# A change to a kernel

A Trainium2 kernel in raw Bass. Each change is traced through the code before it is run; then its result is given, and at the end why.

## The inputs

From the reference program:

~~~python
kernel_name = 'mk_perceiver_d1_seqx_r2_d92c35'
~~~

The reference program's inputs, by name, type and shape:

~~~text
x: float32 [16, 64, 512]
ctx_1024: float32 [16, 1601, 512]
L0_xattn_wq: float32 [512, 512]
L0_xattn_bq: float32 [512]
L0_xattn_wk: float32 [512, 512]
L0_xattn_bk: float32 [512]
L0_xattn_wv: float32 [512, 512]
L0_xattn_bv: float32 [512]
L0_xattn_wo: float32 [512, 512]
L0_xattn_bo: float32 [512]
L0_attn_Wq: float32 [512, 1024]
L0_attn_Wkv: float32 [512, 2048]
L0_attn_Wo: float32 [1024, 512]
L0_attn_bo: float32 [512]
L0_ffn_router_w: float32 [512, 8]
L0_ffn_w0_kernel: float32 [8, 512, 2736]
L0_ffn_w1_kernel: float32 [8, 512, 2736]
L0_ffn_wo_kernel: float32 [8, 2736, 512]
~~~

## The kernel

This version passes the check below. Parts that the changes do not touch are left out, as marked.

~~~python
from contextlib import ExitStack
import concourse.bass as bass
from concourse import mybir
import numpy as np
P = 128
D = 512
KC = D // P
NQ = 64
H = 16
DH = D // H
NK = 1601
CH = 402
NC = 4
LAST = NK - (NC - 1) * CH
KT = -(-NK // P)
HW = 256
EPS = 1e-5
SCALE = DH ** -0.5
SH = 64
SI = H * SH
SSCALE = SH ** -0.5
E = 8
CAP = 32
ROWS = 256
FC = 22
F32 = mybir.dt.float32
F32R = mybir.dt.float32r
ALU = mybir.AluOpType
ACT = mybir.ActivationFunctionType
AX = mybir.AxisListType
def tile_rows(t):
# ... lines 32 to 99 stand in the diff
def cross_numbered(order, start, last=False):
    unit = hi = start
    for kind, n, i, ahead in order:
        if last and ahead:
            continue
        yield kind, n, i, ahead, unit, hi
        unit += kind in "KVtN"
        hi += kind in "KVt"
CROSS_UNITS = sum(item[0] in "KVtN" for item in cross_order())
CROSS_HIS = sum(item[0] in "KVt" for item in cross_order())
assert CROSS_UNITS % BANKS == 0
def cross_attention(nc, x, ctx, wq, bq, wk, bk, wv, bv, ident_in, sel_in, q_scr, o_scr, batches,
                    room, prefetch):
    rows = batches * NQ
    tiles = rows // P
    QN = min(512, rows)
    with ExitStack() as es:
        def sb(name, shape, dt=F32):
            return es.enter_context(nc.sbuf_tensor(name, shape, dt))
        def sem(name):
            return es.enter_context(nc.semaphore(name))
        cxh = room("xa_cxh", 0, [KC, NC * CH], F32R)
        cxl = room("xa_cxl", KC * NC * CH, [KC, NC * CH], F32R)
        wkh = room("xa_wkh", 2 * KC * NC * CH, [KC, D], F32R)
        raw = room("xa_raw", KC * (2 * NC * CH + D), [2, KC, CH], F32)
        wkl = sb("xa_wkl", [P, KC, D], F32R)
        wvh = sb("xa_wvh", [P, KC, D], F32R)
# ... lines 127 to 134 stand in the diff
        qraw = sb("xa_qraw", [P, 4, NQ])
        qbh = sb("xa_qbh", [P, 4, 2, P], F32R)
        qbl = sb("xa_qbl", [P, 4, 2, P], F32R)
        lnbuf = sb("xa_lnbuf", [P, 2048])
# ... lines 139 to 144 stand in the diff
        negmax = sb("xa_negmax", [P, 2])
        rowsum = sb("xa_rowsum", [P, 2, 8])
        total = sb("xa_total", [P, 8])
        inv = sb("xa_inv", [P, 8])
        diag = sb("xa_diag", [P, 8, NQ])
        outT = sb("xa_outT", [P, 4, NQ])
        outn = sb("xa_outn", [P, 4, NQ])
        stat = sb("xa_stat", [P, 2, 6])
        mv = sb("xa_mv", [P, 2, 2])
# ... lines 154 to 160 stand in the diff
        qst = lnbuf[:, :].rearrange("p (a n) -> p a n", a=4)
        sps = es.enter_context(nc.psum_tensor("xa_sps", [P, 4, 512], F32))
        work = es.enter_context(nc.psum_tensor("xa_work", [P, 3, 512], F32))
        ops = es.enter_context(nc.psum_tensor("xa_ops", [P, 512], F32))
        s_const = sem("xa_const")
        s_sel = sem("xa_sel_ready")
        s_wq = sem("xa_wq")
        s_wkv = [sem("xa_wk"), sem("xa_wv")]
        s_x = [sem("xa_x0"), sem("xa_x1")]
        s_raw = [sem("xa_raw0"), sem("xa_raw1")]
        s_qin = sem("xa_qin")
        s_qout = [sem(f"xa_qout{i}") for i in range(4)]
        s_oout = sem("xa_oout")
        s_zero = sem("xa_zero")
        s_whi = sem("xa_whi")
        s_wlo = sem("xa_wlo")
        s_ln = sem("xa_ln")
        s_var = sem("xa_var")
        s_std = sem("xa_std")
        s_xn = sem("xa_xn")
        s_xT = sem("xa_xT")
        s_xTc = sem("xa_xTc")
        s_bqs = sem("xa_bqs_ready")
        s_q = sem("xa_q")
        s_qs = sem("xa_qs")
        s_cxh = sem("xa_cxh_ready")
        s_cx = sem("xa_cx_ready")
        s_full = sem("xa_full")
        s_hi = sem("xa_hi")
        s_evac = sem("xa_evac")
        s_scores = sem("xa_scores")
        s_mx = sem("xa_mx_part")
        s_negmax = sem("xa_negmax_ready")
        s_exp = sem("xa_exp")
        s_pv = sem("xa_pv")
        s_out = sem("xa_out")
        s_tot = sem("xa_tot")
        s_diag = sem("xa_diag_ready")
        s_outr = sem("xa_outn_ready")
        s_qh = sem("xa_qh")
        s_qb = sem("xa_qb")
        QU = 4 * (rows // QN)
        CONSTS = 4 * 16
        prologue = list(cross_numbered(cross_prologue(tiles, QU), 0))
        def unit(b, u):
            return b * CROSS_UNITS + u
        def hi_part(b, h):
# ... lines 208 to 222 stand in the diff
            sp.sem_inc(s_oout, 16)
            for slot in s_qout:
                sp.wait_ge(slot, 16 * (QU // 4))
            sp.dma_start(qraw[:, :, :], q_scr[0, :, :, :]).then_inc(s_qin, 16)
            def batch(b, last):
                if not last:
                    for c in range(NC):
                        sp.wait_ge(s_cx, b * NC + c + 3)
                        chunk(b + 1, c)
                        if c == 1:
                            sp.wait_ge(s_qb, b + 1)
                            sp.dma_start(qraw[:, :, :], q_scr[b + 1, :, :, :]).then_inc(s_qin, 16)
                sp.wait_ge(s_outr, 2 * b + 2)
                sp.dma_start(o_scr[b, :, :, :], outn[:, :, :]).then_inc(s_oout, 16)
            if batches > 1:
                with sp.Fori(0, batches - 1) as b:
                    batch(b, False)
            v_end = max(u for kind, _, _, _, u, _ in cross_numbered(cross_order(), CROSS_PRO, last=True) if kind == "V")
            sp.wait_ge(s_full, unit(batches - 1, v_end) + 1)
            for dst, src, arrived in prefetch:
                sp.dma_start(dst, src).then_inc(arrived, 16)
            batch(batches - 1, True)
# ... lines 245 to 273 stand in the diff
                at_bank = u % BANKS
# ... lines 275 to 286 stand in the diff
                                         sps[:, 0:3, 0:CH], ACT.Exp, bias=negmax[:, n % 2:n % 2 + 1],
                                         accum_out=rowsum[:, 0, n:n + 1])
                    nc.scalar.activation(probs[:, n % 4, 3 * CH:NK], sps[:, 3, 0:LAST], ACT.Exp,
                                         bias=negmax[:, n % 2:n % 2 + 1],
                                         accum_out=rowsum[:, 1, n:n + 1]).then_inc(s_exp, 1)
                elif kind == "K":
                    act.wait_ge(s_full, unit(b, u) + 1)
                    nc.scalar.activation(kth[:, n % 2, at_keys(i)], work[:, at_bank, 0:CH],
                                         ACT.Identity, bias=bias[:, 1, n:n + 1]).then_inc(s_hi, 1)
                elif kind == "V":
                    m = tile_rows(i)
                    act.wait_ge(s_full, unit(b, u) + 1)
                    nc.scalar.activation(vh[0:m, i, :], work[0:m, at_bank, 0:HW], ACT.Copy).then_inc(s_hi, 1)
                elif kind == "t":
                    m, w = tile_rows(2 * i), 256 * min(2, KT - 2 * i)
                    tn = TU * n + i
                    act.wait_ge(s_pv, 4 * TU * b + tn + 1)
                    act.wait_ge(s_full, unit(b, u) + 1)
                    nc.scalar.activation(pth[0:m, tn % 2, 0:w], work[0:m, at_bank, 0:w], ACT.Copy).then_inc(s_hi, 1)
                elif kind == "O":
                    act.wait_ge(s_pv, 4 * TU * b + TU * (n + 1) + 2)
                    for r in range(4):
                        ins = nc.scalar.activation(outT[32 * r:32 * r + 32, n, :],
                                                   ops[32 * r:32 * r + 32, NQ * r:NQ * (r + 1)], ACT.Copy)
                    ins.then_inc(s_out, 1)
                elif kind == "W":
                    act.wait_ge(s_wkv[n], 16)
                    nc.scalar.activation((wkh, wvh)[n][:, :, :], wkv_raw[:, n, :, :], ACT.Copy).then_inc(s_whi, 1)
# ... lines 315 to 324 stand in the diff
                    if n >= 4:
                        act.wait_ge(s_qout[n % 4], 16 * (n // 4))
                    nc.scalar.activation(qst[:, n % 4, 0:QN], sps[:, n % 4, 0:QN], ACT.Identity,
                                         bias=bqs[:, n % 4:n % 4 + 1], scale=SCALE).then_inc(s_qs, 1)
            act.sem_inc(s_exp, 1)
            act.sem_inc(s_out, 1)
            act.wait_ge(s_const, CONSTS)
# ... lines 332 to 339 stand in the diff
                    for step in cross_numbered(cross_order(), CROSS_PRO):
                        item(b, *step)
            for step in cross_numbered(cross_order(), CROSS_PRO, last=True):
                item(batches - 1, *step)
        @block.vector
# ... lines 345 to 360 stand in the diff
                    nc.vector.tensor_reduce(mx[:, a, 0:1], sps[:, 0:3, 0:CH], AX.XY, ALU.max).then_inc(s_mx, 1)
                    nc.vector.tensor_reduce(mx[:, a, 1:2], sps[:, 3, 0:LAST], AX.X, ALU.max).then_inc(s_mx, 1)
                    dve.wait_ge(s_mx, 16 * (b + ahead) + 2 * n + 2)
                    nc.vector.tensor_scalar(negmax[:, a:a + 1], mx[:, a, 0:1], mx[:, a, 1:2], -1.0,
                                            ALU.max, ALU.mult).then_inc(s_negmax, 1)
                elif kind == "K":
                    dve.wait_ge(s_hi, hi_part(b, h) + 1)
                    nc.vector.scalar_tensor_tensor(ktl[:, n % 2, at_keys(i)], work[:, at_bank, 0:CH],
                                                   bias[:, 1, n:n + 1], kth[:, n % 2, at_keys(i)],
                                                   ALU.add, ALU.subtract).then_inc(s_evac, 1)
                elif kind == "V":
                    m = tile_rows(i)
                    dve.wait_ge(s_hi, hi_part(b, h) + 1)
                    nc.vector.tensor_tensor(vl[0:m, i, :], work[0:m, at_bank, 0:HW], vh[0:m, i, :],
                                            ALU.subtract).then_inc(s_evac, 1)
                elif kind == "t":
                    m, w = tile_rows(2 * i), 256 * min(2, KT - 2 * i)
                    a = (TU * n + i) % 2
                    dve.wait_ge(s_hi, hi_part(b, h) + 1)
                    nc.vector.tensor_tensor(ptl[0:m, a, 0:w], work[0:m, at_bank, 0:w], pth[0:m, a, 0:w],
                                            ALU.subtract).then_inc(s_evac, 1)
                elif kind == "D":
                    dve.wait_ge(s_exp, 8 * b + 9)
                    nc.vector.tensor_tensor(total[:, :], rowsum[:, 0, :], rowsum[:, 1, :], ALU.add).then_inc(s_tot, 1)
# ... lines 385 to 387 left out
                    nc.vector.tensor_tensor(diag[:, :, :], eye2[:, :].unsqueeze(1).to_broadcast([P, 8, NQ]),
                                            inv[:, :].unsqueeze(2).to_broadcast([P, 8, NQ]), ALU.mult)\
                      .then_inc(s_diag, 1)
                elif kind == "N":
                    at = (slice(None), slice(2 * n, 2 * n + 2), slice(None))
                    dve.wait_ge(s_oout, 16 * b + 16)
                    dve.wait_ge(s_out, 4 * b + 2 * n + 3)
                    dve.wait_ge(s_full, unit(b, u) + 1)
                    nc.vector.tensor_tensor(outn[at], outT[at],
                                            work[:, at_bank, 0:P].rearrange("p (g n) -> p g n", g=2),
                                            ALU.mult).then_inc(s_evac, 1)
                    dve.wait_ge(s_evac, unit(b, u) + 1)
                    nc.vector.tensor_tensor(outn[at], outn[at],
                                            bias[:, 2, 2 * n:2 * n + 2].unsqueeze(2).to_broadcast([P, 2, NQ]),
                                            ALU.add).then_inc(s_outr, 1)
                elif kind == "W":
                    dve.wait_ge(s_whi, n + 1)
                    nc.vector.tensor_tensor((wkl, wvl)[n][:, :, :], wkv_raw[:, n, :, :], (wkh, wvh)[n][:, :, :],
                                            ALU.subtract).then_inc(s_wlo, 1)
                elif kind == "T":
                    a = n % 2
                    dve.wait_ge(s_x[a], 16 * (n // 2 + 1))
                    nc.vector.bn_stats(stat[:, a, :], xt[:, a, :]).then_inc(s_ln, 1)
                    dve.wait_ge(s_ln, 3 * n + 1)
                    nc.vector.bn_aggr(mv[:, a, :], stat[:, a, :]).then_inc(s_ln, 1)
                    dve.wait_ge(s_ln, 3 * n + 2)
                    nc.vector.tensor_scalar(rstd[:, a, :], mv[:, a, 1:2], EPS, None, ALU.add).then_inc(s_var, 1)
                    dve.wait_ge(s_std, n + 1)
                    nc.vector.reciprocal(rstd[:, a, :], rstd[:, a, :]).then_inc(s_ln, 1)
                    dve.wait_ge(s_ln, 3 * n + 3)
                    if n >= 2:
                        dve.wait_ge(s_xT, n - 1)
                    nc.vector.tensor_scalar(xn[:, a, :], xt[:, a, :], mv[:, a, 0:1], rstd[:, a, :],
                                            ALU.subtract, ALU.mult).then_inc(s_xn, 1)
            dve.wait_ge(s_const, CONSTS)
            for step in prologue:
                item(0, *step)
            dve.wait_ge(s_sel, 32)
            if batches > 1:
                with dve.Fori(0, batches - 1) as b:
                    for step in cross_numbered(cross_order(), CROSS_PRO):
                        item(b, *step)
            for step in cross_numbered(cross_order(), CROSS_PRO, last=True):
                item(batches - 1, *step)
        @block.tensor
        def _(pe):
            def product3(out, lh, ll, rh, rl, start, stop):
                nc.tensor.matmul(out, lh, rh, start=start, stop=False)
                nc.tensor.matmul(out, lh, rl, start=False, stop=False)
                return nc.tensor.matmul(out, ll, rh, start=False, stop=stop)
            def free_bank(b, u):
                if u >= BANKS:
                    pe.wait_ge(s_evac, unit(b, u) - BANKS + 1)
            def item(b, kind, n, i, ahead, u, h):
                at_bank = u % BANKS
                if kind == "S":
# ... lines 444 to 450 stand in the diff
                        ins = product3(sps[:, c, 0:CH], qbh[:, j, n % 2, :], qbl[:, j, n % 2, :],
                                       kth[at], ktl[at], True, True)
                    ins.then_inc(s_scores, 1)
                elif kind == "K":
                    free_bank(b, u)
                    pe.wait_ge(s_cx, NC * (b + ahead) + i + 1)
                    for k in range(KC):
                        w = (slice(None), k, slice(P * n, P * (n + 1)))
                        at = (slice(None), k, at_keys(i))
                        ins = product3(work[:, at_bank, 0:CH], wkh[w], wkl[w], cxh[at], cxl[at],
                                       k == 0, k == KC - 1)
                    ins.then_inc(s_full, 1)
                elif kind == "V":
                    m = tile_rows(i)
                    free_bank(b, u)
                    pe.wait_ge(s_cx, NC * (b + ahead) + tile_chunk(i) + 1)
                    for k in range(KC):
                        at = (slice(None), k, slice(P * i, P * i + m))
                        w = (slice(None), k, slice(HW * n, HW * (n + 1)))
                        ins = product3(work[0:m, at_bank, 0:HW], cxh[at], cxl[at], wvh[w], wvl[w],
                                       k == 0, k == KC - 1)
                    ins.then_inc(s_full, 1)
                elif kind == "t":
# ... lines 474 to 476 left out
                    for tt in range(min(2, KT - 2 * i)):
                        t = 2 * i + tt
                        m = tile_rows(t)
                        for pp in range(2):
                            at = 256 * tt + P * pp
                            ins = nc.tensor.transpose(work[0:m, at_bank, at:at + P],
                                                      probs[:, (2 * n + pp) % 4, P * t:P * t + m], ident[:, :])
                    ins.then_inc(s_full, 1)
                elif kind == "m":
                    pe.wait_ge(s_evac, unit(b, transposed[n, i]) + 1)
                    if i == 0:
                        pe.wait_ge(s_out, 4 * b + n + 1)
                    for tt in range(min(2, KT - 2 * i)):
                        t = 2 * i + tt
                        m = tile_rows(t)
                        v = (slice(0, m), t, slice(P * (n % 2), P * (n % 2 + 1)))
                        at = (slice(0, m), (TU * n + i) % 2, slice(256 * tt, 256 * (tt + 1)))
                        ins = product3(ops[:, 0:256], vh[v], vl[v], pth[at], ptl[at], t == 0, t == KT - 1)
                    ins.then_inc(s_pv, 1)
                elif kind == "N":
                    pe.wait_ge(s_diag, b + 1)
                    free_bank(b, u)
                    for pp in range(2):
                        ins = nc.tensor.matmul(work[:, at_bank, 0:P], sel[:, pp, :],
                                               diag[:, 4 * n + pp:4 * n + pp + 3:2, :],
                                               start=(pp == 0), stop=(pp == 1))
                    ins.then_inc(s_full, 1)
                elif kind == "W":
# ... lines 505 to 520 stand in the diff
                        ins = nc.tensor.matmul(sps[:, n % 4, 0:QN], wq_sb[:, k, P * (n % 4):P * (n % 4 + 1)],
# ... lines 522 to 533 stand in the diff
                with pe.Fori(0, batches - 1) as b:
                    for step in cross_numbered(cross_order(), CROSS_PRO):
                        item(b, *step)
            transposed = {(n, i): u for kind, n, i, _, u, _ in cross_numbered(cross_order(), CROSS_PRO, last=True) if kind == "t"}
            for step in cross_numbered(cross_order(), CROSS_PRO, last=True):
                item(batches - 1, *step)
SELF_STEPS = [("TQ", 0), ("O1", 1), ("TL", -1), ("S", 0), ("TX", 1), ("LG", -1), ("SM", 0), ("QK", 1), ("TP", 0),
              ("V0", 1), ("O2", 0), ("V1", 1)]
SELF_UNITS = {"TQ": 0, "TL": 1, "O1": 1, "LG": 1, "S": 0, "SM": 0, "TX": 1, "QK": 4, "TP": 4, "V0": 1, "V1": 1, "O2": 1}
RING = 3
SELF_PER = sum(SELF_UNITS.values())
assert SELF_PER % RING == 0
def numbered(kinds, at):
    first = {}
    for kind in kinds:
        first[kind] = at
        at += SELF_UNITS[kind]
    return first, at
SELF_PROLOGUE, _n = numbered(["O1", "TX", "QK", "V0", "V1"], 0)
SELF_START = _n - SELF_UNITS["TL"] - SELF_UNITS["LG"]
SELF_BODY, _n = numbered([kind for kind, _ in SELF_STEPS], SELF_START)
# ... lines 555 to 557 left out
def self_weights(nc, es, wqkv, wo1, wo2):
    KI = SI // P
    base = -(-nc.sbuf_base // 32) * 32
    es.enter_context(nc.sbuf_tensor("room", [P, ROOM], F32))
# ... lines 562 to 567 left out
    for n, src in enumerate([wo1] + sources):
        raw = place(f"sa_raw{n}", piece * n, [KC, D], F32)
        loads.append((raw[:, :, :], src, es.enter_context(nc.semaphore(f"sa_weights{n}"))))
# ... lines 571 to 573 left out
def self_attention(nc, x, o_scr, prefetch, lo, bo1, bo2, router, ident_in, x2_scr, xn_scr, lg_scr, tiles):
    with ExitStack() as es:
        def sb(name, shape, dt=F32):
            return es.enter_context(nc.sbuf_tensor(name, shape, dt))
        def sem(name):
            return es.enter_context(nc.semaphore(name))
# ... lines 580 to 583 left out
        raw = [dst for dst, _, _ in prefetch[1:]]
        s_weights = [sem for _, _, sem in prefetch]
# ... lines 586 to 590 left out
        ident = sb("sa_ident", [P, P])
# ... lines 592 to 597 left out
        xn = sb("sa_xn", [P, D])
        xTh = sb("sa_xTh", [P, KC, P], F32R)
        xTl = sb("sa_xTl", [P, KC, P], F32R)
        rows = sb("sa_rows", [P, 3, SI])
# ... lines 602 to 616 left out
        s_const = sem("sa_const")
        s_whi = sem("sa_whi")
        s_wlo = sem("sa_wlo")
        s_zero = sem("sa_zero")
# ... lines 621 to 627 left out
        s_xn = sem("sa_xn_ready")
# ... lines 629 to 660 left out
        def number(kind, tb, i=0):
            c, n = first(kind, tb)
            return n * SELF_PER + c + i
        def bank(kind, tb, i=0):
            return (first(kind, tb)[0] + i) % RING
        def uses(kind, tb, i=0):
            c, n = first(kind, tb)
            return n * (SELF_PER // RING) + (c + i) // RING
        def filled(eng, kind, tb, i=0):
            eng.wait_ge(s_full, number(kind, tb, i) + 1)
        def emptied(eng, kind, tb, i=0):
            eng.wait_ge(s_free[bank(kind, tb, i)], uses(kind, tb, i) + 1)
# ... lines 673 to 685 left out
        def _(sp):
            def inputs(t):
                sp.dma_start(oin[:, :, 0:NQ], o_scr[2 * t, :, :, :]).then_inc(s_oin, 16)
                sp.dma_start(oin[:, :, NQ:P], o_scr[2 * t + 1, :, :, :]).then_inc(s_oin, 16)
# ... lines 690 to 692 left out
            sp.dma_start(ident[:, :], ident_in).then_inc(s_const, 16)
            sp.dma_start(bos[:, 0, :], bo1.to_broadcast([P, D])).then_inc(s_const, 16)
            sp.dma_start(bos[:, 1, :], bo2.to_broadcast([P, D])).then_inc(s_const, 16)
            sp.dma_start(router_sb[:, :, :], router).then_inc(s_const, 16)
# ... lines 697 to 707 left out
            sp.wait_ge(s_lgo, 16 * tiles + 16)
        @block.scalar
        def _(act):
# ... lines 711 to 713 left out
            def step(kind, t, tb):
                if kind == "O1":
                    root(0, t)
                elif kind == "TX":
                    filled(act, kind, tb)
                    nc.scalar.activation(xTh[:, :, :], ring[:, bank(kind, tb), :].rearrange("p (k n) -> p k n", k=KC),
                                         ACT.Copy).then_inc(s_xTh, 1)
                elif kind in ("QK", "V0", "V1"):
                    n0 = {"QK": 0, "V0": 4, "V1": 5}[kind]
                    for i in range(SELF_UNITS[kind]):
                        n = n0 + i
                        filled(act, kind, tb, i)
                        nc.scalar.activation(rows[:, n // 2, D * (n % 2):D * (n % 2 + 1)],
                                             ring[:, bank(kind, tb, i), :], ACT.Copy).then_inc(s_free[bank(kind, tb, i)], 1)
                elif kind == "TQ":
                    for i in range(2):
                        act.wait_ge(s_tq, 4 * t + i + 1)
                        nc.scalar.activation(qT[:, 4 * i:4 * i + 4, :],
                                             big[:, i, :].rearrange("p (r n) -> p r n", r=4), ACT.Copy).then_inc(s_qT, 1)
# ... lines 733 to 737 left out
                elif kind == "LG":
                    filled(act, kind, tb)
                    act.wait_ge(s_lgo, 16 * t + 16)
                    nc.scalar.activation(lg[:, :], ring[:, bank(kind, tb), 0:E], ACT.Copy).then_inc(s_free[bank(kind, tb)], 1)
                elif kind == "TP":
                    for i in range(4):
# ... lines 744 to 746 left out
                        nc.scalar.activation(pT[:, i % 2, :, :], ring[:, bank(kind, tb, i), :]
                                             .rearrange("p (h n) -> p h n", h=4), ACT.Copy).then_inc(s_free[bank(kind, tb, i)], 1)
# ... lines 749 to 755 left out
                elif kind == "TL":
# ... lines 757 to 759 left out
                    nc.scalar.activation(xn3T[:, :, :], ring[:, bank(kind, tb), :].rearrange("p (k n) -> p k n", k=KC),
                                         ACT.Copy).then_inc(s_free[bank(kind, tb)], 1)
# ... lines 762 to 767 left out
            for n in range(SELF_PIECES):
                act.wait_ge(s_weights[n + 1], 16)
                nc.scalar.activation(piece(wqh, woh, n), raw[n], ACT.Copy).then_inc(s_whi, 1)
# ... lines 771 to 784 left out
            for s in (s_x2o, s_xno):
                act.wait_ge(s, 16 * tiles)
        @block.vector
        def _(dve):
            def layer_norm(a, t, src, dst, s_dst, out_wait=None):
# ... lines 790 to 794 left out
                nc.vector.tensor_scalar(rstd[:, a, :], mv[:, a, 1:2], EPS, None, ALU.add).then_inc(s_var[a], 1)
# ... lines 796 to 800 left out
                nc.vector.tensor_scalar(dst, src, mv[:, a, 0:1], rstd[:, a, :], ALU.subtract, ALU.mult).then_inc(s_dst, 1)
            def step(kind, t, tb):
                if kind == "O1":
                    dve.wait_ge(s_xin, 16 * t + 16)
                    nc.vector.tensor_tensor(xb[:, :], xin[:, :], bos[:, 0, :], ALU.add).then_inc(s_xb, 1)
# ... lines 806 to 809 left out
                    nc.vector.tensor_tensor(x1[:, :], ring[:, bank(kind, tb), :], xb[:, :], ALU.add).then_inc(s_free[bank(kind, tb)], 1)
                    emptied(dve, kind, tb)
                    layer_norm(0, t, x1[:, :], xn[:, :], s_xn)
                elif kind == "TX":
                    dve.wait_ge(s_xTh, t + 1)
                    nc.vector.tensor_tensor(xTl[:, :, :], ring[:, bank(kind, tb), :].rearrange("p (k n) -> p k n", k=KC),
                                            xTh[:, :, :], ALU.subtract).then_inc(s_free[bank(kind, tb)], 1)
                elif kind == "TQ":
# ... lines 818 to 823 left out
                    nc.vector.tensor_tensor(x1b[:, :], x1[:, :], bos[:, 1, :], ALU.add).then_inc(s_x1b, 1)
                elif kind == "S":
                    dve.wait_ge(s_s, t + 1)
                    nc.vector.tensor_reduce(mx[half(0), :], scores(0), AX.X, ALU.max).then_inc(s_sm, 1)
                elif kind == "SM":
                    for b in range(2):
                        if b:
                            nc.vector.tensor_reduce(mx[half(1), :], scores(1), AX.X, ALU.max).then_inc(s_sm, 1)
                        dve.wait_ge(s_sm, 4 * t + b + 1)
                        nc.vector.tensor_tensor(pc[half(b), :, :], scores(b),
                                                mx[half(b), :].unsqueeze(2).to_broadcast([NQ, H, NQ]),
                                                ALU.subtract).then_inc(s_sub, 1)
                    dve.wait_ge(s_exp, 2 * t + 2)
                    nc.vector.tensor_reduce(tot[:, 0, :], pc[:, :, :], AX.X, ALU.add).then_inc(s_sm, 1)
# ... lines 838 to 844 left out
                elif kind == "TP":
                    for i in range(4):
                        dve.wait_ge(s_aTh, 4 * t + i + 1)
                        for hh in range(2):
                            src = big[half(hh), i, :].rearrange("p (r n) -> p r n", r=2)
                            at = (half(hh), slice(2 * i, 2 * i + 2), slice(None))
                            ins = nc.vector.tensor_tensor(aTl[at], src[:, :, P * hh:P * (hh + 1)], aTh[at], ALU.subtract)
                        ins.then_inc(s_aTl, 1)
                elif kind == "O2":
# ... lines 854 to 857 left out
                    nc.vector.tensor_tensor(x2[:, :], ring[:, bank(kind, tb), :], x1b[:, :], ALU.add).then_inc(s_free[bank(kind, tb)], 1)
# ... lines 859 to 863 left out
            nc.vector.memset(prob[:, :, :], 0.0).then_inc(s_zero, 1)
            dve.wait_ge(s_const, CONSTS)
            for n in range(SELF_PIECES):
                dve.wait_ge(s_whi, n + 1)
                nc.vector.tensor_tensor(lo[n][:, :, :], raw[n], piece(wqh, woh, n), ALU.subtract).then_inc(s_wlo, 1)
# ... lines 869 to 872 left out
            nc.vector.memset(kbd[:, :, :], 0.0).then_inc(s_zero, 1)
            dve.wait_ge(s_zero, 2)
# ... lines 875 to 879 left out
        def _(pe):
# ... lines 881 to 892 left out
            def step(kind, t, tb):
# ... lines 894 to 901 left out
                elif kind == "TX":
                    free_bank(kind, tb)
                    pe.wait_ge(s_xn, t + 1)
                    turn4(dst, xn).then_inc(s_full, 1)
                elif kind in ("QK", "V0", "V1"):
                    emptied(pe, "TX", tb)
                    n0 = {"QK": 0, "V0": 4, "V1": 5}[kind]
                    for i in range(SELF_UNITS[kind]):
                        free_bank(kind, tb, i)
                        n = n0 + i
                        if isinstance(t, int) and t == 0:
                            pe.wait_ge(s_wlo, n + 1)
# ... lines 914 to 918 left out
                elif kind == "TQ":
                    for i in range(4):
                        emptied(pe, "QK", tb - 1, i)
                        turn4(big[:, i, :], rows[:, i // 2, D * (i % 2):D * (i % 2 + 1)]).then_inc(s_tq, 1)
# ... lines 923 to 949 left out
                elif kind == "O2":
                    if isinstance(t, int) and t == 0:
                        pe.wait_ge(s_wlo, 8)
# ... lines 953 to 969 left out
            pe.wait_ge(s_const, CONSTS)
# ... lines 971 to 979 left out
G = 8
SLOTS = E * CAP
class ExpertWeights:
    def __init__(self, nc, es):
        def sb(name, shape, dt=F32):
            return es.enter_context(nc.sbuf_tensor(name, shape, dt))
        def sem(name):
            return es.enter_context(nc.semaphore(name))
# ... lines 988 to 1001 left out
def experts(nc, x2_scr, xn_scr, lg_scr, w01, wout, tri_in, rowc_in, ident_in, eo_scr, out):
    with ExitStack() as es:
        def sb(name, shape, dt=F32):
            return es.enter_context(nc.sbuf_tensor(name, shape, dt))
# ... lines 1006 to 1008 left out
        ident = sb("mo_ident", [P, P])
# ... lines 1010 to 1012 left out
def route(nc, xn_scr, lg_scr, tri_in, rowc_in, ident_in, w01, wout, xeh, xel, gates, ident, w):
    with ExitStack() as es:
        def sb(name, shape, dt=F32):
            return es.enter_context(nc.sbuf_tensor(name, shape, dt))
        def sem(name):
            return es.enter_context(nc.semaphore(name))
        GE = [P, G, E]
        lg = sb("ro_lg", GE)
        xn = sb("ro_xn", [P, G, D])
# ... lines 1022 to 1025 left out
        raw = sb("ro_raw", GE)
# ... lines 1027 to 1038 left out
        pp = es.enter_context(nc.psum_tensor("ro_pp", [P, 2, 512], F32))
        pd = es.enter_context(nc.psum_tensor("ro_pd", [P, 4, 512], F32))
        s_in = sem("ro_in")
        s_xn = sem("ro_xn_in")
# ... lines 1043 to 1051 left out
        s_x = sem("ro_x")
# ... lines 1053 to 1058 left out
        def _(sp):
# ... lines 1060 to 1062 left out
            sp.dma_start(ident[:, :], ident_in).then_inc(s_in, 16)
            sp.dma_start(xn[:, :, :], xn_scr.rearrange("g p m -> p g m")).then_inc(s_xn, 16)
# ... lines 1065 to 1072 left out
        def _(pool):
# ... lines 1074 to 1080 left out
            nc.gpsimd.tensor_tensor(w.wol[:, 0, :], w.rawo[:, 0, :], w.woh[:, 0, :], ALU.subtract).then_inc(w.s_lo, 1)
# ... lines 1082 to 1087 left out
        def _(act):
            act.wait_ge(s_d, 1)
            nc.scalar.activation(ex[:, :, :], ex[:, :, :], ACT.Exp).then_inc(s_ex, 1)
            for n in range(2):
                act.wait_ge(w.s_r01[n], 16)
                nc.scalar.activation(w.flat01(w.w01h, n), w.raw01[:, n, :], ACT.Copy).then_inc(w.s_h01, 1)
                if n == 0:
                    act.wait_ge(w.s_ro[0], 16)
                    nc.scalar.activation(w.woh[:, 0, :], w.rawo[:, 0, :], ACT.Copy).then_inc(w.s_ho, 1)
# ... lines 1097 to 1103 left out
        def _(dve):
# ... lines 1105 to 1167 left out
            for n in range(2 * G):
                g, kk = n // 2, n % 2
                dve.wait_ge(s_xh, n + 1)
                for k in range(2):
                    at = (slice(None), 2 * kk + k, slice(None), slice(CAP * g, CAP * (g + 1)))
# ... lines 1173 to 1175 left out
        def _(pe):
# ... lines 1177 to 1196 left out
def run_experts(nc, x2_scr, w01, wout, eo_scr, xeh, xel, gates, ident, w, out):
    with ExitStack() as es:
        def sb(name, shape, dt=F32):
            return es.enter_context(nc.sbuf_tensor(name, shape, dt))
        def sem(name):
            return es.enter_context(nc.semaphore(name))
# ... lines 1203 to 1245 left out
        def _(sp):
# ... lines 1247 to 1262 left out
        def _(pool):
# ... lines 1264 to 1270 left out
        def _(act):
# ... lines 1272 to 1309 left out
        def _(dve):
# ... lines 1311 to 1344 left out
        def _(pe):
# ... lines 1346 to 1356 left out
            def step(half, par, e, head, tail, no_next2, no_next):
# ... lines 1358 to 1365 left out
                for r in range(2):
                    at = (slice(None), par, slice(P * r, P * (r + 1)))
# ... lines 1368 to 1388 left out
def perceiver_layer(nc, x, ctx, xwq, xbq, xwk, xbk, xwv, xbv, xwo, xbo, wqkv, wo, bo, router, w01, wout,
                    ident, heads, tri, rowc, out):
    batches = ctx.shape[0]
    tiles = batches * NQ // P
    def scratch(name, shape):
        return nc.dram_tensor(name, shape, F32, kind="Internal").ap()
# ... lines 1395 to 1409 left out
def constants():
    ident = np.eye(P, dtype=np.float32)
    heads = np.zeros((P, 2, P), np.float32)
    for pair in range(2):
        for h in range(2):
            at = DH * (2 * pair + h)
# ... lines 1416 to 1421 left out
def lay_out(x, ctx_1024, L0_xattn_wq, L0_xattn_bq, L0_xattn_wk, L0_xattn_bk, L0_xattn_wv, L0_xattn_bv, L0_xattn_wo,
# ... lines 1423 to 1435 left out
    ident, heads, tri, rowc = constants()
# ... lines 1437 to 1461 left out
~~~

## The check

Each version is built for the chip and then run in the instruction-level simulator with its race detector on. The run must end, and the outputs must be finite and agree with the reference within bounds. A version can fail by a data race, a semaphore race, a deadlock, NaN or inf, wrong values, a read of memory that it has not written, or a refusal by the build. The simulator fills memory that was never written with NaN and refuses most reads of bytes that still belong to an earlier tile. The race detector takes semaphore waits and drains, with what follows from them, as order. Queue order serves between TensorE's matmuls and transposes, except in the row-tile case below; on another engine it does not order a compute instruction's write after an earlier compute instruction's read, whatever the distance. It also counts as data races, when nothing orders them, two engines on one PSUM bank and 32-partition quadrant, reads included; two matmuls from different row tiles of one tiling mode into one bank and quadrant; and two Pool instructions in which different Q7 cores both read or both write the same 16 partitions, the cores being counted from each operand's start partition. A wait on an engine's compute instruction covers its earlier compute instructions. Most reads of SBUF or PSUM bytes last written under another tensor's name are refused, padding included.

## Change 1, to the kernel above

~~~diff
--- before.py
+++ after.py
@@ -32,68 +32,66 @@
     return min(P, NK - P * t)
 def tile_chunk(t):
     return (min(P * t + P, NK) - 1) // CH
-def freed_by(t):
-    return [c for c in range(NC) if min(CH * (c + 1) - 1, NK - 1) // P == t]
 TU = (KT + 1) // 2
 def cross_order():
-    def softmax(n, ahead=0):
-        return ("S", n, 0, ahead), ("E", n, 0, ahead)
     order = []
     for g in range(4):
         ahead = int(g >= 2)
-        s1, e1 = softmax((2 * g + 2) % 8, int(g == 3))
-        s2, e2 = softmax((2 * g + 3) % 8, int(g == 3))
-        j, j_ahead = (g + 2) % 4, ahead
-        ks = [("K", j, c, j_ahead) for c in range(NC)]
+        s1, e1, s2, e2 = ((kind, (2 * g + n) % 8, 0, int(g == 3)) for n in (2, 3) for kind in "SE")
+        k = [("K", (g + 2) % 4, c, ahead) for c in range(NC)]
         t = [("t", g, d, 0) for d in range(TU)]
         m = [("m", g, d, 0) for d in range(TU)]
+        x = [("X", 0, c, 1) for c in range(NC)]
         if g == 3:
             order.append(("D", 0, 0, 0))
-        order += [s1, t[0]]
-        if g:
+        order += [t[0], s1]
+        if g % 2 or g == 2:
+            if g != 2:
+                order.append(("m", g - 1, TU - 1, 0))
             order.append(("O", g - 1, 0, 0))
-        order += [ks[0], e1, t[1], m[0], ks[1], t[2], m[1]]
+        order += [k[0], e1, t[1], m[0]]
+        order += [x[2]] if g == 2 else []
+        order += [k[1], t[2], m[1]]
+        order += [x[3]] if g == 2 else []
         if g % 2 == 0:
-            order += [s2, ks[2], e2, t[3], m[2], ks[3]]
-            if g == 2:
-                order.append(("Q", 0, 0, 1))
-            order += [t[4], m[3], t[5], m[4], t[6], m[5], m[6]]
+            order += [s2, t[3], m[2], k[2], e2, t[4], m[3], k[3], t[5], m[4]]
+            order += [("Q", 0, 0, 1)] if g == 2 else []
+            order += [t[6], m[5]]
         else:
             v = [("V", 1 - g // 2, n, int(g == 3)) for n in range(KT)]
-            order += [ks[2], t[3], m[2], ks[3], s2, t[4], m[3], v[0], e2, v[1], t[5], m[4], v[2], v[3]]
-            order += [("X", 0, c, 1) for c in freed_by(3) if g == 1]
-            order += [t[6], m[5], v[4], m[6], v[5]]
+            order += [k[2], t[3], m[2], s2, t[4], m[3], k[3], e2, v[0], v[1], t[5], m[4], v[2], v[3],
+                      t[6], m[5], v[4], m[6], v[5]]
             if g == 3:
                 order.append(("O", 3, 0, 0))
             for n in range(6, KT):
                 order.append(v[n])
                 if g == 3 and n in (7, 9):
                     order.append(("N", (n - 7) // 2, 0, 0))
-                if g == 1:
-                    order += [("X", 0, c, 1) for c in freed_by(n)]
+                if g == 1 and n in (6, 8):
+                    order.append(x[(n - 6) // 2])
     return order
 def cross_prologue(tiles, q_units):
-    order = [("W", 0), ("X", 0), ("K", 0, 0), ("K", 1, 0), ("W", 1)]
-    c = 1
-    for t in range(tiles):
-        if t % 2 == 0 and c < NC:
-            order.append(("X", c))
-        order.append(("T", t))
-        if c < NC:
-            order.append(("K", t % 2, c))
-            c += t % 2
-    for c in range(c, NC):
+    done = tiles * 4 // q_units
+    order = [("T", t) for t in range(done)]
+    for n in range(q_units):
+        order.append(("U", n))
+        if done + n < tiles:
+            order.append(("T", done + n))
+        if n == min(3, q_units - 1):
+            order += [("W", 0), ("X", 0)]
+        if n > 3:
+            order.append(("K", (n - 4) % 2, (n - 4) // 2))
+            if n == 5:
+                order.append(("X", 1))
+    if q_units <= 4:
+        order += [("K", 0, 0), ("K", 1, 0), ("X", 1), ("K", 0, 1), ("K", 1, 1)]
+    for c in range(2, NC):
         order += [("X", c), ("K", 0, c), ("K", 1, c)]
-    for n in range(max(KT, q_units)):
-        if n < q_units:
-            order.append(("U", n))
-        if n < KT:
-            order.append(("V", 0, n))
-    order += [("Q", 0), ("S", 0), ("E", 0), ("S", 1), ("E", 1)]
-    full = []
-    for kind, n, *i in order:
-        full.append((kind, 0, n, 0) if kind == "X" else (kind, n, i[0] if i else 0, 0))
-    return full
+    order.append(("W", 1))
+    v = [("V", 0, n) for n in range(KT)]
+    order += v[:KT - 5] + [("Q", 0), ("S", 0)] + v[KT - 5:KT - 3] + [("E", 0), ("S", 1)] + v[KT - 3:] + [("E", 1)]
+    assert sum(item[0] == "K" for item in order) == 2 * NC
+    return [("X", 0, item[1], 0) if item[0] == "X" else (item + (0, 0))[:3] + (0,) for item in order]
 ROOM = 3 * SI * KC + D * SI // P + D * KC
 BANKS = 3
 CROSS_PRO = 2 * NC + KT
@@ -127,8 +125,11 @@
         wvl = sb("xa_wvl", [P, KC, D], F32R)
         kth = sb("xa_kth", [P, 2, NC * CH], F32R)
         ktl = sb("xa_ktl", [P, 2, NC * CH], F32R)
-        vh = sb("xa_vh", [P, KT, HW], F32R)
-        vl = sb("xa_vl", [P, KT, HW], F32R)
+        v_at = -(-nc.sbuf_base // 32) * 32
+        sb("xa_vroom", [P, 2 * KT * HW])
+        vh = nc.alloc_sbuf_tensor_at("xa_vh", [P, KT, HW], F32R, offset=v_at)
+        vl = nc.alloc_sbuf_tensor_at("xa_vl", [P, KT, HW], F32R, offset=v_at + 4 * KT * HW)
+        xnT = nc.alloc_sbuf_tensor_at("xa_xnT", [P, KC, rows], F32, offset=v_at)
         probs = sb("xa_probs", [P, 4, NC * CH])
         pth = sb("xa_pth", [P, 2, 512], F32R)
         ptl = sb("xa_ptl", [P, 2, 512], F32R)
@@ -139,6 +140,7 @@
         ident = sb("xa_ident", [P, P])
         sel = sb("xa_sel", [P, 2, P])
         eye2 = sb("xa_eye2", [P, NQ])
+        zero = sb("xa_zeros", [P, 1])
         bqs = sb("xa_bqs", [P, 4])
         bias = sb("xa_bias", [P, 3, 4])
         mx = sb("xa_mx", [P, 2, 2])
@@ -154,7 +156,6 @@
         rstd = sb("xa_rstd", [P, 2, 1])
         pf = probs[:, :, :].rearrange("p a n -> p (a n)")
         wkv_raw = pf[:, 0:4096].rearrange("p (a k n) -> p a k n", a=2, k=KC)
-        xnT = pf[:, 0:4096].rearrange("p (k n) -> p k n", k=KC)
         wq_sb = pf[:, 4096:6144].rearrange("p (k n) -> p k n", k=KC)
         xt = lnbuf[:, 0:1024].rearrange("p (a n) -> p a n", a=2)
         xn = lnbuf[:, 1024:2048].rearrange("p (a n) -> p a n", a=2)
@@ -208,15 +209,25 @@
             return b * CROSS_HIS + h
         def at_keys(c):
             return slice(CH * c, CH * (c + 1))
+        def query_block(r):
+            return (slice(32 * r, 32 * r + 32), slice(None), r // 2, slice(NQ * (r % 2), NQ * (r % 2 + 1)))
+        def load_x(eng, t):
+            eng.dma_start(xt[:, t % 2, :], x[t, :, :]).then_inc(s_x[t % 2], 16)
         block = es.enter_context(nc.Block())
         @block.sync
         def _(sp):
             def chunk(b, c):
                 sp.dma_start(raw[:, c % 2, :, :], ctx[b, c, :, :, :]).then_inc(s_raw[c % 2], 16)
+            for t in range(2):
+                load_x(sp, t)
+            sp.dma_start(ident[:, :], ident_in).then_inc(s_const, 16)
+            for n, v in enumerate((bq, bk, bv)):
+                sp.dma_start(bias[:, n, :], v).then_inc(s_const, 16)
+            sp.dma_start(wq_sb, wq).then_inc(s_wq, 16)
             sp.dma_start(wkv_raw[:, 0, :, :], wk).then_inc(s_wkv[0], 16)
             chunk(0, 0)
+            chunk(0, 1)
             sp.dma_start(wkv_raw[:, 1, :, :], wv).then_inc(s_wkv[1], 16)
-            chunk(0, 1)
             for c in range(2, NC):
                 sp.wait_ge(s_cx, c - 1)
                 chunk(0, c)
@@ -245,29 +256,42 @@
             sp.wait_ge(s_oout, 16 * batches + 16)
         @block.gpsimd
         def _(pool):
-            def load_x(t):
-                pool.dma_start(xt[:, t % 2, :], x[t, :, :]).then_inc(s_x[t % 2], 16)
-            load_x(0)
-            pool.dma_start(ident[:, :], ident_in).then_inc(s_const, 16)
-            for n, v in enumerate((bq, bk, bv)):
-                pool.dma_start(bias[:, n, :], v).then_inc(s_const, 16)
-            load_x(1)
+            nc.gpsimd.memset(zero[:, :], 0.0).then_inc(s_zero, 1)
+            nc.gpsimd.memset(qbh[:, :, :, :].bitcast(F32), 0.0).then_inc(s_zero, 1)
+            nc.gpsimd.memset(qbl[:, :, :, :].bitcast(F32), 0.0).then_inc(s_zero, 1)
             pool.dma_start(sel[:, :, :], sel_in[:, 0:2 * P].rearrange("p (a n) -> p a n", a=2)).then_inc(s_sel, 16)
             pool.dma_start(eye2[:, :], sel_in[:, 2 * P:2 * P + NQ]).then_inc(s_sel, 16)
-            nc.gpsimd.memset(qbh[:, :, :, :].bitcast(F32), 0.0).then_inc(s_zero, 1)
-            nc.gpsimd.memset(qbl[:, :, :, :].bitcast(F32), 0.0).then_inc(s_zero, 1)
-            for t in range(2, tiles):
-                pool.wait_ge(s_xn, t - 1)
-                load_x(t)
-                if t == min(3, tiles - 1):
-                    pool.dma_start(wq_sb, wq).then_inc(s_wq, 16)
-            if tiles <= 2:
-                pool.dma_start(wq_sb, wq).then_inc(s_wq, 16)
             for u in range(QU):
                 pool.wait_ge(s_qs, u + 1)
                 b0 = (u // 4) * (QN // NQ)
                 pool.dma_start(q_scr[b0:b0 + QN // NQ, :, u % 4, :].rearrange("b p n -> p b n"),
                                qst[:, u % 4, 0:QN].rearrange("p (b n) -> p b n", n=NQ)).then_inc(s_qout[u % 4], 16)
+            def item(b, kind, n, i, ahead, u, h):
+                if kind == "X":
+                    pool.wait_ge(s_cxh, NC * (b + ahead) + i + 1)
+                    nc.gpsimd.tensor_tensor(cxl[:, :, at_keys(i)], raw[:, i % 2, :, :], cxh[:, :, at_keys(i)],
+                                            ALU.subtract).then_inc(s_cx, 1)
+                elif kind == "Q":
+                    if ahead:
+                        pool.wait_ge(s_scores, 8 * b + 8)
+                    pool.wait_ge(s_qin, 16 * (b + ahead) + 16)
+                    for r in range(4):
+                        q = qraw[32 * r:32 * r + 32, :, :]
+                        ins = nc.gpsimd.tensor_tensor(qbh[query_block(r)], q,
+                                                      zero[32 * r:32 * r + 32, :].unsqueeze(2).to_broadcast([32, 4, NQ]),
+                                                      ALU.add)
+                    ins.then_inc(s_qh, 1)
+                    pool.wait_ge(s_qh, b + ahead + 1)
+                    for r in range(4):
+                        at = query_block(r)
+                        ins = nc.gpsimd.tensor_tensor(qbl[at], qraw[32 * r:32 * r + 32, :, :], qbh[at], ALU.subtract)
+                    ins.then_inc(s_qb, 1)
+            pool.wait_ge(s_zero, 3)
+            item(0, "Q", 0, 0, 0, 0, 0)
+            if batches > 1:
+                with pool.Fori(0, batches - 1) as b:
+                    for step in cross_numbered(cross_order(), CROSS_PRO):
+                        item(b, *step)
         @block.scalar
         def _(act):
             def item(b, kind, n, i, ahead, u, h):
@@ -275,12 +299,6 @@
                 if kind == "X":
                     act.wait_ge(s_raw[i % 2], 16 * (2 * (b + ahead) + i // 2 + 1))
                     nc.scalar.activation(cxh[:, :, at_keys(i)], raw[:, i % 2, :, :], ACT.Copy).then_inc(s_cxh, 1)
-                elif kind == "Q":
-                    act.wait_ge(s_qin, 16 * (b + ahead) + 16)
-                    for r in range(4):
-                        ins = nc.scalar.activation(qbh[32 * r:32 * r + 32, :, r // 2, NQ * (r % 2):NQ * (r % 2 + 1)],
-                                                   qraw[32 * r:32 * r + 32, :, :], ACT.Copy)
-                    ins.then_inc(s_qh, 1)
                 elif kind == "E":
                     act.wait_ge(s_negmax, 8 * (b + ahead) + n + 1)
                     nc.scalar.activation(probs[:, n % 4, 0:3 * CH].rearrange("p (c n) -> p c n", c=3),
@@ -315,10 +333,11 @@
                 elif kind == "T":
                     act.wait_ge(s_var, n + 1)
                     nc.scalar.activation(rstd[:, n % 2, :], rstd[:, n % 2, :], ACT.Sqrt).then_inc(s_std, 1)
-                    act.wait_ge(s_wlo, 2)
                     act.wait_ge(s_xT, n + 1)
+                    if n + 2 < tiles:
+                        load_x(act, n + 2)
                     nc.scalar.activation(xnT[:, :, P * n:P * (n + 1)],
-                                         sps[:, n % 4, :].rearrange("p (k n) -> p k n", k=KC),
+                                         ops[:, :].rearrange("p (k n) -> p k n", k=KC),
                                          ACT.Copy).then_inc(s_xTc, 1)
                 elif kind == "U":
                     act.wait_ge(s_q, n + 1)
@@ -332,8 +351,6 @@
             nc.scalar.mul(bqs[:, :], bias[:, 0, :], SCALE).then_inc(s_bqs, 1)
             act.wait_ge(s_bqs, 1)
             for step in prologue:
-                if step[0] == "Q":
-                    act.wait_ge(s_zero, 2)
                 item(0, *step)
             if batches > 1:
                 with act.Fori(0, batches - 1) as b:
@@ -345,16 +362,10 @@
         def _(dve):
             def item(b, kind, n, i, ahead, u, h):
                 at_bank = u % BANKS
-                if kind == "X":
-                    dve.wait_ge(s_cxh, NC * (b + ahead) + i + 1)
+                if kind == "X" and not ahead:
+                    dve.wait_ge(s_cxh, i + 1)
                     nc.vector.tensor_tensor(cxl[:, :, at_keys(i)], raw[:, i % 2, :, :], cxh[:, :, at_keys(i)],
                                             ALU.subtract).then_inc(s_cx, 1)
-                elif kind == "Q":
-                    dve.wait_ge(s_qh, b + ahead + 1)
-                    for r in range(4):
-                        at = (slice(32 * r, 32 * r + 32), slice(None), r // 2, slice(NQ * (r % 2), NQ * (r % 2 + 1)))
-                        ins = nc.vector.tensor_tensor(qbl[at], qraw[32 * r:32 * r + 32, :, :], qbh[at], ALU.subtract)
-                    ins.then_inc(s_qb, 1)
                 elif kind == "S":
                     a = n % 2
                     dve.wait_ge(s_scores, 8 * (b + ahead) + n + 1)
@@ -444,7 +455,7 @@
                     j = n // 2
                     if n % 2 == 0:
                         pe.wait_ge(s_qb, b + ahead + 1)
-                        pe.wait_ge(s_evac, unit(b, u) - BANKS)
+                        pe.wait_ge(s_evac, k_done(b, n, u))
                     pe.wait_ge(s_exp, 8 * (b + ahead) + n + 1)
                     for c in range(NC):
                         at = (slice(None), j % 2, at_keys(c))
@@ -505,16 +516,15 @@
                     pe.wait_ge(s_wlo, n + 1)
                 elif kind == "T":
                     pe.wait_ge(s_xn, n + 1)
-                    if n >= 4:
-                        pe.wait_ge(s_xTc, n - 3)
+                    if n:
+                        pe.wait_ge(s_xTc, n)
                     for k in range(KC):
-                        ins = nc.tensor.transpose(sps[:, n % 4, P * k:P * (k + 1)], xn[:, n % 2, P * k:P * (k + 1)],
+                        ins = nc.tensor.transpose(ops[:, P * k:P * (k + 1)], xn[:, n % 2, P * k:P * (k + 1)],
                                                   ident[:, :])
                     ins.then_inc(s_xT, 1)
                 elif kind == "U":
-                    if n == 0:
-                        pe.wait_ge(s_wq, 16)
-                        pe.wait_ge(s_xTc, tiles)
+                    pe.wait_ge(s_wq, 16)
+                    pe.wait_ge(s_xTc, (n // 4 + 1) * (QN // P))
                     if n >= 4:
                         pe.wait_ge(s_qs, n - 3)
                     for k in range(KC):
@@ -522,12 +532,17 @@
                                                xnT[:, k, QN * (n // 4):QN * (n // 4 + 1)],
                                                start=(k == 0), stop=(k == KC - 1))
                     ins.then_inc(s_q, 1)
+            k_end = {n: u for kind, n, i, _, u, _ in cross_numbered(cross_order(), CROSS_PRO) if kind == "K" and i == NC - 1}
+            def k_done(b, n, u):
+                if n == 2 or u < CROSS_PRO:
+                    return unit(b, u) - BANKS
+                return unit(b, k_end[n // 2]) + 1
             pe.sem_inc(s_pv, 2)
             pe.wait_ge(s_const, CONSTS)
-            pe.wait_ge(s_sel, 32)
             for step in prologue:
                 if step[0] == "S":
                     pe.wait_ge(s_qs, QU)
+                    pe.wait_ge(s_sel, 32)
                 item(0, *step)
             if batches > 1:
                 transposed = {(n, i): u for kind, n, i, _, u, _ in cross_numbered(cross_order(), CROSS_PRO) if kind == "t"}
~~~

### Trace

1. Hunks in order.
   - Lines 32–99: `freed_by` goes. The orders are rewritten: X is placed explicitly in the loop, and the prologue now interleaves T, U, W, X and K.
   - 127: `xa_vroom` backs `vh`, `vl` and a new `xnT` at offset `v_at`.
   - 139: new `zero` [P,1].
   - 154: the `xnT` view of `probs` goes. `wq_sb`, `xt` and `xn` stay.
   - 208: `query_block`, `load_x`, and loads moved to SP.
   - 245: Pool gets memsets (`s_zero` 3), the q_scr stores, X-low parts and Q.
   - 275: ACT loses Q.
   - 315: ACT's T loses the `s_wlo` wait, issues `load_x(act, n + 2)` and reads `ops`.
   - 332: the `s_zero` wait before Q goes.
   - 345: DVE keeps X only for the prologue and loses Q.
   - 444 and 522: PE's S wait becomes `k_done`.
   - 505: T transposes into `ops`, and U waits on part of `s_xTc`. The `s_sel` wait moves to S.

2. Sizes. `route` loads `xn_scr.rearrange("g p m -> p g m")` into `xn = sb("ro_xn", [P, G, D])` with G = 8, so there are 8 tiles of 128 rows. Thus rows = 1024, batches = 16, QN = 512 and QU = 4·2 = 8. The scratch allocation is not printed, but the load into a [P, 8, D] tile fixes the count.

3. Prologue by hand with tiles = 8, q_units = 8. `done` = 8·4//8 = 4. The order is T0 T1 T2 T3, U0 T4, U1 T5, U2 T6, U3 T7 W0 X0, U4 K00, U5 K10 X1, U6 K01, U7 K11, then X2 K K, X3 K K, W1, V0–V7, Q S0, V8 V9, E0 S1, V10–V12, E1. K counts 8, so the assertion holds. Units are 8 + 13 = 21 = CROSS_PRO, a multiple of 3.

4. `xa_vroom`: 2·13·256·4 = 26624 B. `vh` takes 13312 B and `vl` 13312 B. `xnT` takes 4·1024·4 = 16384 B, so it lies over all of `vh` and the first 3072 B of `vl`. Does a V write meet a U read? ACT writes `vh` after `act.wait_ge(s_full, ...)` for a V matmul, which PE runs after U7. The Trainium skill's TensorE page states that MATMULs complete in program order, so U's reads are over. DVE writes `vl` after `s_hi`, which follows. `vh[0:m]` is read only where it was written (m = 65 on the last tile). No conflict here.

5. `ops` for T. PE's T(n) waits `s_xTc` ≥ n, so ACT has copied tile n−1 before the bank is overwritten. U4 waits `s_xTc` ≥ (4//4+1)·4 = 8, so all copies precede any `m` into `ops`. This one is ordered.

6. `wkv_raw` and `wq_sb`, views of `probs`. W1 reads pf 2048:4096. E0 and E1 write pf 0:3216 after `s_negmax`, issued by DVE after its W1 subtraction. U reads pf 4096:6144, and E2 comes long after the PE work that its scores wait covers. The removed `s_wlo` wait is not needed, since `xnT` no longer shares these bytes.

7. Now `lnbuf`, 2048 elements, whose definitions do not change. `qst = lnbuf[:, :].rearrange("p (a n) -> p a n", a=4)` gives slots 0:512, 512:1024, 1024:1536 and 1536:2048. `xt = lnbuf[:, 0:1024]` gives xt[0] = 0:512 and xt[1] = 512:1024. `xn = lnbuf[:, 1024:2048]` gives xn[0] and xn[1] as the other two. So qst slots 0 to 3 are xt[0], xt[1], xn[0], xn[1]. Formerly every T preceded every U: U0 waited `s_xTc` ≥ tiles. Are the two still apart?

8. Follow ACT. T2 waits `s_xT` ≥ 3, then `load_x(act, 4)` starts a DMA into xt[0], incrementing `s_x[0]` to 48. T3 starts `load_x(act, 5)` into xt[1]. Then U0: `act.wait_ge(s_q, n + 1)` with value 1, and `nc.scalar.activation(qst[:, n % 4, 0:QN], ...)` writes lnbuf 0:512, the same bytes as tile 4 of x.

9. Does a wait order the U0 write after the x4 DMA and after DVE's reads of it? ACT's U0 waits only `s_q` ≥ 1. PE's U0 waits `s_wq` ≥ 16 and `s_xTc` ≥ 4. `s_xTc` = 4 is ACT's own copy of T3, which depends on DVE's T3 and not on T4. Only DVE waits `s_x[0]` ≥ 48, at T4, and neither PE nor ACT has waited on anything from T4 by then. The DMA page of the Trainium skill names the completion semaphore as the ordering a kernel author has; issuing the DMA from ACT does not order its data before a later ACT write. So the DMA write and the ACT write of lnbuf 0:512 are unordered.

10. DVE's T4 then reads xt[0] with `bn_stats` and again with the normalising `tensor_scalar`; U0's write is unordered with the first of these too. The same holds for U1 against x5 in xt[1]. U2 writes qst slot 2 = xn[0] after ACT's T5. T6's `tensor_scalar` into xn[0] waits only `s_xT` ≥ 5, so the two writes are unordered. Pool's store of `qst` slot 0 to `q_scr` reads bytes that T4's `load_x(act, 6)` overwrites, with no `s_qout` wait before that load. The fault therefore recurs for several tiles, and the values would also be damaged.

11. Could a hang come sooner? ACT T0–T3 need x0 and x1 from SP, `s_var` from DVE and `s_xT` from PE, all free to run. U0 needs `s_wq`, loaded by SP without a wait. No cycle stands before U0.

12. Legality of the new Pool operands: all lie in SBUF. In Q both inputs start at partition 32r, and `zero` is written before `pool.wait_ge(s_zero, 3)`. The memset of `qbh` runs from partition 0 and the block writes from 32r, so different cores write the same partitions; that same wait orders them. The builder gets nothing visibly illegal.

13. Loop X: Pool's subtraction waits `s_cxh`, SP's next chunk waits `s_cx`. The remaining S change, `k_done`, makes PE wait for the key units. These come after the prologue in any case.

14. Weighing: the aliasing of `qst` with `xt` and `xn` is reached at the first U, in every run with 8 tiles, and no wait separates the accesses. The race detector should report it before any output is compared. Forecast: a data race on `xa_lnbuf` between the x4 load or its DVE reads and the U0 evacuation.

Verdict before the run: it fails with a data race (chance of passing: 5 in 100).

### Result

The version failed with a data race.

~~~text
RaceCondition: Single-core race (core 0)
WRITE(xa_lnbuf) without proper synchronization with prior op READ(xa_lnbuf) which is DVE instruction #21, but this WRITE is only synchronized with DVE instructions through #20.
Prior Instruction I-1047 : DVE BNStats wait:S[xa_x0]>=48 out=[dt.float32@xa_stat_set:[[12, 128], [1, 6]]] in=[dt.float32@xa_lnbuf_set:[[2048, 128], [1, 512]]]  update:S[xa_ln]++1
Current Instruction I-279 : ACT Activation wait:S[xa_q]>=1 out=[dt.float32@xa_lnbuf_set:[[2048, 128], [1, 512]]] in=[dt.float32@xa_sps_set:[[2048, 128], [1, 512]], dt.float32@xa_bqs_set:[[4, 128], [1, 1]], 0.1767766952966369, 0] func=ActivationFunctionType.Identity  update:S[xa_qs]++1
~~~

## Trying a fix

Steps 7 to 10 found this fault. The reader is DVE #21, `BNStats` I-1047, T4 on `xa_lnbuf` at `xa_x0` >= 48; the writer is ACT I-279, the U0 evacuation, which waits only `xa_q` >= 1. A repair needs `qst` off `lnbuf`: `xa_vroom` has 10240 B beyond `xnT`, and `qst` takes 8192.

~~~diff
--- before.py
+++ after.py
@@ -160,5 +160,5 @@
         xt = lnbuf[:, 0:1024].rearrange("p (a n) -> p a n", a=2)
         xn = lnbuf[:, 1024:2048].rearrange("p (a n) -> p a n", a=2)
-        qst = lnbuf[:, :].rearrange("p (a n) -> p a n", a=4)
+        qst = nc.alloc_sbuf_tensor_at("xa_qst", [P, 4, 512], F32, offset=v_at + 4 * KC * rows)
         sps = es.enter_context(nc.psum_tensor("xa_sps", [P, 4, 512], F32))
         work = es.enter_context(nc.psum_tensor("xa_work", [P, 3, 512], F32))
@@ -433,4 +433,7 @@
             dve.wait_ge(s_const, CONSTS)
             for step in prologue:
+                if step[:3] == ("V", 0, 0):
+                    for slot in s_qout:
+                        dve.wait_ge(slot, 16 * (QU // 4))
                 item(0, *step)
             dve.wait_ge(s_sel, 32)
~~~

`qst` now spans bytes 16384 to 24576 of the 26624 in `xa_vroom`, clear of `xnT`, `vh`, `xt` and `xn`. It lies under `vl` only, so DVE waits for both stores of each slot before its first V. Those stores need only ACT's U steps, which precede V, so no cycle forms. The remaining risk is a hidden fault in the moved Pool work or the new order; the printed waits appear to cover both. Chance of passing: 83 in 100.

The patched version failed with a data race.

~~~text
RaceCondition: Serialization hazard (Pool instruction with Q7 core 2 reading SBUF partitions 32-47 then Pool instruction with Q7 core 0 reading SBUF partitions 32-47): the earlier instruction is Pool instruction #30 and engine Pool is only synchronized with Pool instructions through #28 when the current instruction issues; two Q7 cores both reading, or both writing, the same 16 SBUF partitions at the same time can corrupt data and hang the Pool engine (seen on trn2 hardware). Make the Pool engine wait for the earlier instruction's completion before it issues the current one.
Earlier instruction:
[cut]
~~~

### A second try, on top of the first

The `xa_lnbuf` race is gone; another fault that it hid now shows. The message, cut before the operands, has Pool #30 reading partitions 32-47 with core 2 and a later Pool instruction reading them with core 0, Pool being synchronized only through #28. Reading those with core 2 takes a start at partition 0, as in the X subtraction; core 0 fits Q, whose operands start at 32r. Change 1 put both on Pool, and `cross_order` runs X3 before Q in the loop. Q waits for `s_scores` and `s_qin`, and neither follows from X3. A repair can hold Q until X3's `s_cx` increment, count NC * (b + ahead) + NC. Q to the next X needs nothing: ACT's X follows its E, which needs S and so `s_qb`. The prologue Q has its `s_zero` wait.

~~~diff
--- before.py
+++ after.py
@@ -274,4 +274,5 @@
                 elif kind == "Q":
                     if ahead:
+                        pool.wait_ge(s_cx, NC * (b + ahead) + NC)
                         pool.wait_ge(s_scores, 8 * b + 8)
                     pool.wait_ge(s_qin, 16 * (b + ahead) + 16)
~~~

At the loop's Q in iteration b, DVE has given `s_cx` its 4 prologue increments and Pool 4 per iteration, so the count is 4b + 8, exactly the new wait, with X3 issued before it. No cycle forms, and the later increments come from Pool after the wait. It covers X0 to X3 before any 32r operand. The remaining risk is a further fault that this one hid in the reordered loop. Chance of passing: 84 in 100.

The patched version passed the check.

The run confirms both repairs together; the patched version was not run on a chip, and no run took the `s_cx` wait without the move of `qst`. It cures both faults. The first forecast's "the printed waits appear to cover both" was false: none ordered X3 before Q. The first try's "A repair needs `qst` off `lnbuf`" was too strong: putting every T before U0 again would also keep the two apart, without the interleaving. Given up: Q beside X3, and V0 to V2 on DVE beside the stores, since `qst` begins at vl[3]; the `s_qout` waits could stand before V3.

## Why change 1 failed

The deciding rule, that a write needs synchronization with an earlier read, is the message's. The Trainium skill's overview calls unsynced concurrent access a real hazard. The earlier kernel shared the bytes of `lnbuf` safely: all T came first and PE's U0 waited `pe.wait_ge(s_xTc, tiles)`.

By the code a chip would be harmed: T4's last `tensor_scalar` waits `s_std` 5, which ACT raises after U0, so it reads xt[0] after U0 has written q there (not run).

The second fault has its own rule, from the check: two Pool instructions in which different Q7 cores both read or both write the same 16 partitions need a wait that covers the earlier one, or an explicit drain, between them, whatever tensors they name. Pool's program order supplies neither. Before the change X-low and Q's subtraction ran on DVE, so no Pool X stood before a Pool Q. That hazard is real on trn2.

The trace in hindsight. The forecast was right. Steps 7 to 9 decided it.

Step 10 is false once. "T6's `tensor_scalar` into xn[0] waits only `s_xT` ≥ 5": it also waits `s_std` 7, which ACT raises after U2, so those two writes are ordered. Its "unordered with the first of these too" is right: of T4's two reads only `bn_stats` is unordered, since `s_std` 5 puts the normalising read after U0.

Step 6's "pf 0:3216" should be 0:1601 and 1608:3209. Step 1's "Pool gets" counts the `q_scr` stores and two memsets that Pool already had.

The store against `load_x(act, 6)` is real in the code (no run reported it); the patched version's separate `qst` removes it.

Step 2 inferred 8 tiles from `G`, with the scratch shapes left out; the first message confirms at least five. Step 12 tested only the memsets against Q, and step 13 followed loop X only through `s_cxh` and `s_cx`. Neither set X against the Q that follows it on Pool, and the first try's run failed there.

To carry over. When a prologue is reordered so that two phases once separated by a full wait interleave, check every buffer that both phases view under different names, and count which instruction each remaining wait really covers. When work moves to Pool, also compare the start partitions of any two Pool instructions with neither a wait that covers the earlier one nor an explicit drain between them, since program order does not keep the Q7 cores apart.
